# A change to a kernel

A Trainium2 kernel in Tile for eight cores. Each change is traced through the code before it is run; then its result is given, and at the end why.

## The inputs

From the reference program:

~~~python
kernel_name = 'mk_macaron_d1_jaxref_r8_261d13'
~~~

The reference program's inputs, by name, type and shape, before any split over the cores:

~~~text
L0_attn_resid: bfloat16 [4, 1024, 128]
L0_attn_W_Q: bfloat16 [128, 16, 64]
L0_attn_W_K: bfloat16 [128, 16, 64]
L0_attn_W_V: bfloat16 [128, 16, 64]
L0_attn_W_out: bfloat16 [64, 16, 128]
L0_attn_b_out: bfloat16 [128]
L0_ffn_wqkv: bfloat16 [2, 128, 1536]
L0_ffn_q_scale: bfloat16 [2, 64]
L0_ffn_k_scale: bfloat16 [2, 64]
L0_ffn_wo: bfloat16 [2, 512, 128]
L0_ffn_ln_g: bfloat16 [2, 128]
L0_ffn_ln_b: bfloat16 [2, 128]
L0_ffn_w1: bfloat16 [2, 128, 682]
L0_ffn_b1: bfloat16 [2, 682]
L0_ffn_w2: bfloat16 [2, 341, 128]
L0_ffn_b2: bfloat16 [2, 128]
~~~

## The kernel

This version passes the check below. Parts that the changes do not touch are left out, as marked.

~~~python
import math
import numpy as np
import ml_dtypes
import concourse.bass as bass
import concourse.tile as tile
from concourse import mybir
from concourse.replica_groups import get_cc_xor_peer_info
from concourse.libnrt import (
    get_dma_mask_from_physical,
    logical_to_physical_core_id,
    CoreAddress,
)
BF = mybir.dt.bfloat16
F32 = mybir.dt.float32
AF = mybir.ActivationFunctionType
OP = mybir.AluOpType
ET = mybir.EngineType
T = 580
OFF = 444
HEADS = 8
CHUNKS = [(0, 324), (324, 256)]
TILES = [(0, 68, 0, 68)] + [(4 + 64 * (m - 1), 128, 4 + 64 * m, 64) for m in range(1, 9)]
BLOCKS = [(0, 68)] + [(68 + 128 * i, 128) for i in range(4)]
SHIFT = 20.0
SUM_LO, SUM_HI = 1e-32, 1e32
HT = [(0, 128), (128, 128), (256, 85)]
def input_shard_spec():
    return {}
def _tables():
    half = np.arange(0, 64, 2, dtype=np.float64)
    inv = 1.0 / 10000.0 ** (half / 64)
    t = np.arange(T, dtype=np.float64)
    fr = t[None, :] * inv[:, None]
    base = (half + 0.4 * 64) / (1.4 * 64)
    power = (t - 288) / 32.0
    sc = base[:, None] ** power[None, :]
    c, s = np.cos(fr), np.sin(fr)
    tab = np.stack([c * sc, s * sc, c / sc, s / sc], 0)
    tab = np.tile(tab[:, None], (1, 4, 1, 1)).reshape(4, 128, T)
    return np.ascontiguousarray(tab.transpose(1, 0, 2)).astype(np.float32)
def _fallback(tc, ins, out):
    nc = tc.nc
    I32 = mybir.dt.int32
    V = nc.vector
    AX = mybir.AxisListType.X
    resid = ins["L0_attn_resid"]
    with tc.tile_pool(name="fbc", bufs=1) as cp, tc.tile_pool(name="fbw", bufs=2) as wk, tc.tile_pool(
        name="fbp", bufs=2, space=bass.MemoryType.PSUM
    ) as ps:
# ... lines 50 to 64 left out
        fcs = cp.tile([128, fcat.shape[1]], BF, name="fb_c")
        nc.sync.dma_start(out=fcs[:], in_=fd[:, :])
        IDN, BAND, TRI, FILL = fcs[:, 0:128], fcs[:, 128:384], fcs[:, 384:512], fcs[:, 512:640]
        TAB = fcs[:, 640:1664].rearrange("p (a t d) -> p a t d", a=4, t=8)
        def load(shape, src, name, np_=128):
            tl = cp.tile(shape, BF, name=name)
            nc.sync.dma_start(out=tl[0:np_], in_=src)
            return tl
        wqkv = load([128, 2, 1536], ins["L0_ffn_wqkv"][:, :, :].rearrange("l d n -> d l n"), "f_wqkv")
        w1 = load([128, 2, 682], ins["L0_ffn_w1"][:, :, :].rearrange("l d n -> d l n"), "f_w1")
        wo = cp.tile([128, 2, 4, 128], BF, name="f_wo")
        w2 = cp.tile([128, 2, 3, 128], BF, name="f_w2")
        for l in range(2):
            nc.sync.dma_start(
                out=wo[:, l], in_=ins["L0_ffn_wo"][l, :, :].rearrange("(c p) n -> p c n", p=128)
            )
            nc.sync.dma_start(
# ... lines 82 to 85 left out
        wat = cp.tile([128, 3, 1024], BF, name="f_wat")
        for i, nm in enumerate(("L0_attn_W_Q", "L0_attn_W_K", "L0_attn_W_V")):
            nc.sync.dma_start(out=wat[:, i, :], in_=ins[nm][:, :, :].rearrange("d h k -> d (h k)"))
        wout = cp.tile([128, 8, 128], BF, name="f_wout")
# ... lines 90 to 94 left out
        def row(src, n, name):
            tl = cp.tile([128, n], BF, name=name)
            nc.sync.dma_start(out=tl[:], in_=src.to_broadcast([128, n]))
            return tl
# ... lines 99 to 107 left out
        def p1():
            return ps.tile([128, 512], F32, name="f_p1", tag="f_p1", bufs=4)
        def trans(dst, src, ks):
            pt = p1()[:].bitcast(BF)
            for i, (o, w) in enumerate(ks):
                nc.tensor.transpose(pt[0:w, i * 128 : i * 128 + 128], src[:, o : o + w], IDN)
            for i, (o, w) in enumerate(ks):
                V.tensor_copy(dst[0:w, i, :], pt[0:w, i * 128 : i * 128 + 128])
        def small(n=1):
            return wk.tile([128, n], F32, name=f"f_s{n}", bufs=8)
        def ln(dst, src):
# ... lines 119 to 121 left out
            xc = wk.tile([128, 128], F32, name="f_xc")
            V.tensor_scalar(xc[:], src, m[:], None, OP.add)
            sq = wk.tile([128, 128], F32, name="f_sq")
# ... lines 125 to 131 left out
        def softmax_pv(s, n, vsrc, dst):
# ... lines 133 to 135 left out
            e = wk.tile([128, 1024], BF, name="f_e")
# ... lines 137 to 140 left out
            eT = wk.tile([128, 8, 128], BF, name="f_eT")
            nb = n // 128
            trans(eT, e, [(128 * k, 128) for k in range(nb)])
            z = p1()
            for k in range(nb):
                nc.tensor.matmul(
                    z[:, 0:64], lhsT=eT[:, k, :], rhs=vsrc(k), start=k == 0, stop=k == nb - 1
                )
            V.tensor_scalar(dst, z[:, 0:64], r[:], None, OP.mult)
        def shifted(X):
            S = wk.tile([128, 1032], BF, name="f_S", bufs=1)
            V.memset(S[64:128, 0:1], 0.0)
            for ti in range(8):
                xb = wk.tile([128, 128], BF, name="f_xb")
                V.tensor_copy(xb[:], X[:, ti, :])
                pt = p1()[:].bitcast(BF)
                nc.tensor.transpose(pt[:, 0:128], xb[:], IDN)
                V.tensor_copy(S[0:64, ti * 128 : ti * 128 + 128], pt[0:64, 0:128])
                V.tensor_copy(S[64:128, ti * 128 + 1 : ti * 128 + 129], pt[64:128, 0:128])
            return S
        def layer(X, l):
            S = shifted(X)
            qT = [wk.tile([128, 4, 1024], BF, name=f"f_qT{i}", bufs=1) for i in range(2)]
            v = wk.tile([128, 8, 512], BF, name="f_v", bufs=1)
            for ti in range(8):
                tk = slice(ti * 128, ti * 128 + 128)
                for i in range(3):
# ... lines 168 to 174 left out
                    a = wk.tile([128, 512], F32, name="f_a")
                    b = wk.tile([128, 512], F32, name="f_b")
# ... lines 177 to 189 left out
                    o = wk.tile([128, 512], BF, name="f_o")
# ... lines 191 to 198 left out
            for tq in range(8):
                o = wk.tile([128, 512], BF, name="f_ao")
                k0 = max(tq - 1, 0)
                n = (tq + 1 - k0) * 128
                for h in range(8):
# ... lines 204 to 212 left out
                    s = wk.tile([128, 1024], F32, name="f_sc")
# ... lines 214 to 217 left out
                oT = wk.tile([128, 4, 128], BF, name="f_oT")
                trans(oT, o, [(128 * k, 128) for k in range(4)])
                pt = p1()
                for k in range(4):
                    nc.tensor.matmul(
                        pt[:, 0:128], lhsT=oT[:, k, :], rhs=wo[:, l, k, :], start=k == 0, stop=k == 3
                    )
                V.tensor_tensor(X[:, tq, :], X[:, tq, :], pt[:, 0:128], OP.add)
            S = shifted(X)
            for ti in range(8):
                pt = p1()[:].bitcast(BF)
                nc.tensor.transpose(pt[:, 0:128], S[:, ti * 128 : ti * 128 + 128], IDN)
                hs = wk.tile([128, 128], F32, name="f_hs")
                V.tensor_copy(hs[:], pt[:, 0:128])
                ln(hs[:], hs[:])
                V.tensor_tensor(hs[:], hs[:], lg[l][:], OP.mult)
                hb = wk.tile([128, 128], BF, name="f_hb")
                V.tensor_tensor(hb[:], hs[:], lb[l][:], OP.add)
                hT = wk.tile([128, 1, 128], BF, name="f_hT")
                trans(hT, hb, [(0, 128)])
                ag = []
                for part in range(2):
# ... lines 240 to 247 left out
                    a = wk.tile([128, 341], F32, name=f"f_g{part}")
# ... lines 249 to 251 left out
                gg = wk.tile([128, 341], BF, name="f_gg")
                V.tensor_tensor(gg[:], ag[0][:], ag[1][:], OP.mult)
                gT = wk.tile([128, 3, 128], BF, name="f_gT")
# ... lines 255 to 262 left out
        def ffn(R):
            X = wk.tile([128, 8, 128], F32, name="f_X", bufs=1)
            for ti in range(8):
                ln(X[:, ti, :], R[:, ti, :])
            for l in range(2):
                layer(X, l)
            V.scalar_tensor_tensor(R[:], X[:], 0.5, R[:], OP.mult, OP.add)
        def causal(R):
            xT = wk.tile([128, 8, 128], BF, name="f_xT", bufs=1)
            for ti in range(8):
                xb = wk.tile([128, 128], BF, name="f_xb")
# ... lines 274 to 276 left out
            O = wk.tile([128, 8, 1024], BF, name="f_O", bufs=1)
            v = wk.tile([128, 8, 1024], BF, name="f_cv", bufs=1)
# ... lines 279 to 289 left out
            for j in range(8):
                qk = [wk.tile([128, 1024], BF, name=f"f_cq{i}", bufs=1) for i in range(2)]
# ... lines 292 to 302 left out
                for hh in range(2):
                    h = 2 * j + hh
                    r = slice(64 * hh, 64 * hh + 64)
                    for tq in range(8):
                        n = (tq + 1) * 128
                        s = wk.tile([128, 1024], F32, name="f_sc")
# ... lines 309 to 327 left out
            for tq in range(8):
                oT = wk.tile([128, 8, 128], BF, name="f_eT")
# ... lines 330 to 339 left out
        with tc.For_i(0, 4, 1) as b:
            xb = wk.tile([128, 8, 128], BF, name="f_x", bufs=1)
            nc.sync.dma_start(out=xb[:], in_=rf[bass.ds(b, 1)].squeeze(0))
            R = wk.tile([128, 8, 128], F32, name="f_R", bufs=1)
# ... lines 344 to 347 left out
            yo = wk.tile([128, 8, 128], BF, name="f_y", bufs=1)
            V.tensor_copy(yo[:], R[:])
            nc.sync.dma_start(out=of[bass.ds(b, 1)].squeeze(0), in_=yo[:])
def kernel(tc, ins, outs):
    nc = tc.nc
    A = lambda n: ins[n]
# ... lines 354 to 356 left out
    with ExitStack() as st:
        cp = st.enter_context(tc.tile_pool(name="const", bufs=1))
        wk = st.enter_context(tc.tile_pool(name="work", bufs=2))
        ps = st.enter_context(tc.tile_pool(name="psum", bufs=1, space=bass.MemoryType.PSUM))
        TSET = {AF.Ln: "natural_log_exp_and_others", AF.Exp: "natural_log_exp_and_others",
                AF.Gelu: "gelu_and_others"}
        tstate = {"set": None, "pre": None, "users": []}
        def nosync(inst, to, why):
            tc.add_manual_dep(
                inst.ins,
                to.ins.name,
                mybir.DependencyInfo(
                    mybir.DependencyClass.NoSync, mybir.DependencyReason.DATA
                ),
                reason=why,
            )
# ... lines 373 to 390 left out
        def const_np(eng, arr, name):
            d = nc.inline_tensor(arr.astype(ml_dtypes.bfloat16), name=name)
            t = cp.tile(list(arr.shape), BF, name=name + "_sb")
            eng.dma_start(out=t[:], in_=d[tuple(slice(None) for _ in arr.shape)])
            return t
# ... lines 396 to 416 left out
        sqk = cp.tile([8, 128], BF, name="sqk")
# ... lines 418 to 424 left out
        wqkv = cp.tile([128, 2, 1536], BF, name="wqkv")
        nc.scalar.dma_start(out=wqkv[:, 0, :], in_=A("L0_ffn_wqkv")[0, :, :])
        xt = cp.tile([128, 5, 128], BF, name="xt")
# ... lines 428 to 434 left out
        tabs = cp.tile([128, 4, T], BF, name="tabs")
        nc.sync.dma_start(out=tabs[:], in_=tabd[:, :, :])
        cb_ = const_np(nc.sync, cb, "masks")
        vec = cp.tile([128, 128], BF, name="vec")
        nc.vector.memset(vec[:], 0.0)
        w1 = cp.tile([128, 2, 682], BF, name="w1")
        nc.sync.dma_start(out=w1[:], in_=A("L0_ffn_w1")[:, :, :].rearrange("l d n -> d l n"))
        wo = cp.tile([128, 2, 4, 128], BF, name="wo")
        nc.sync.dma_start(
            out=wo[:], in_=A("L0_ffn_wo")[:, :, :].rearrange("l (c p) n -> p l c n", p=128)
        )
        nc.sync.dma_start(out=vec[0:2, :], in_=A("L0_ffn_ln_g")[:, :])
# ... lines 447 to 456 left out
        w2 = cp.tile([128, 2, 3, 128], BF, name="w2")
# ... lines 458 to 466 left out
        wat = cp.tile([128, 3, 512], BF, name="wat")
# ... lines 468 to 473 left out
        wout = cp.tile([128, 4, 128], BF, name="wout")
# ... lines 475 to 482 left out
        IDN = cc_[:, 0:128]
        CEN = cc_[:, 128:256]
        ONE = cc_[:, 256:384]
        BLK = cc_[:, 384:512]
        TRI = cb_[:, 0:128]
        MKL = cb_[:, 128:640].rearrange("p (r c) -> p r c", r=4)
        MKR = cb_[:, 640:1168].rearrange("p (r c) -> p r c", r=4)
        fc = cp.tile([128, 3], F32, name="fc")
# ... lines 491 to 493 left out
        IHALF = cp.tile([128, 128], BF, name="ihalf")
        def one(tag, name="ps"):
            return ps.tile([128, 512], F32, name=name, tag=tag, bufs=2)
        def sc2(name="sc"):
            return ps.tile([128, 2, 512], F32, name=name, tag="sc", bufs=2)
        def hot(pt, lhsT, rhs, n=128):
            m = lhsT.shape[-1]
            nc.tensor.matmul(
                pt[0:m, 512 - n : 512], lhsT=lhsT, rhs=rhs[:, 0:n], start=False, stop=True,
                skip_group_check=True,
            )
# ... lines 505 to 510 left out
        scol = cp.tile([128, 8], F32, name="scol")
        nc.vector.tensor_copy(scol[:], svt[:, 0:8])
        wqk = cp.tile([128, 2, 2, 2, 2, 4, 32], BF, name="wqk")
        tb = cp.tile([128, 2, 2, 2, 2, T], BF, name="tb")
# ... lines 515 to 543 left out
        col = cp.tile([128, 32], F32, name="col")
        lbb = cp.tile([128, 2], BF, name="lbb")
        LG = lambda l: col[:, l : l + 1]
        B2 = lambda l: col[:, 4 + l : 5 + l]
        BOUT = col[:, 6:7]
        def B1C(l, part, i):
            r = 16 + 2 * l + part if i == 2 else 8 + (l * 2 + part) * 2 + i
            return col[0 : HT[i][1], r : r + 1]
        w1f = cp.tile([128, 2, 682], BF, name="w1f")
        b1c = cp.tile([128, 2, 6], F32, name="b1c")
        w2h = cp.tile([128, 3, 128], BF, name="w2h")
        b2h = cp.tile([128, 1], F32, name="b2h")
        b2row = cp.tile([128, 128], F32, name="b2row")
        b2m = cp.tile([128, 128], BF, name="b2m")
        def late_setup():
            vtb = one("mm")[:].bitcast(BF)
            nc.tensor.transpose(vtb[:, 0:128], vec[:], IDN)
            nc.vector.tensor_copy(col[:], vtb[:, 0:32])
            nc.vector.tensor_copy(lbb[:], vtb[:, 2:4])
            nc.vector.tensor_scalar_mul(IHALF[:], IDN, 0.5)
            for l in range(2):
                nc.vector.tensor_scalar_mul(w1f[:, l, :], w1[:, l, :], LG(l))
                pb = one("mm")
                for part in range(2):
                    for i, (o, n) in enumerate(HT):
                        c = part * 3 + i
                        nc.tensor.matmul(
                            pb[0:n, c : c + 1],
                            lhsT=w1[:, l, part * 341 + o : part * 341 + o + n],
                            rhs=lbb[:, l : l + 1],
                            start=True,
                            stop=True,
                        )
                for part in range(2):
                    for i, (o, n) in enumerate(HT):
                        c = part * 3 + i
                        nc.vector.tensor_tensor(
                            b1c[0:n, l, c : c + 1],
                            pb[0:n, c : c + 1],
                            B1C(l, part, i),
                            OP.add,
                        )
            nc.vector.tensor_scalar_mul(w2h[:, 0:2, :], w2[:, 1, 0:2, :], 0.5)
            nc.vector.tensor_scalar_mul(w2h[0:85, 2, :], w2[0:85, 1, 2, :], 0.5)
            nc.vector.tensor_scalar_mul(b2h[:], B2(1), 0.5)
            nc.vector.tensor_copy(b2m[:], B2(1).to_broadcast([128, 128]))
            pt = one("mm")
            nc.tensor.matmul(pt[:, 0:128], lhsT=b2m[:], rhs=IHALF[:], start=True, stop=True)
            nc.vector.tensor_copy(b2row[:], pt[:, 0:128])
            layer_tables(1)
        vb = [cp.tile([128, 10, 8, 65], BF, name=f"vb{i}") for i in range(2)]
        for v in vb:
            nc.gpsimd.memset(v[:, :, :, 64:65], 1.0)
        NREC = 32
        recs = cp.tile([128, NREC, 8], F32, name="recs")
        nc.gpsimd.memset(recs[:], 1.0)
        recn = [0]
        def ln_T(src, dst, n):
            pt = one("mm")
            nc.tensor.matmul(pt[:, :n], lhsT=CEN, rhs=src, start=True, stop=True)
            hot(pt, CEN, src)
            sq = wk.tile([128, 512], BF, name="lnsq")
            actf(sq[:, :n], pt[:, :n], AF.Square)
            pv = one("mm")
            nc.tensor.matmul(pv[:, :n], lhsT=ONE, rhs=sq[:, :n], start=True, stop=True)
            hot(pv, ONE, sq)
            rs = wk.tile([128, 512], F32, name="lnlv")
            actf(rs[:, :n], pv[:, :n], AF.Ln, bias=fc[:, 0:1])
            actf(rs[:, :n], rs[:, :n], AF.Exp, scale=-0.5)
            nc.vector.tensor_tensor(dst, pt[:, :n], rs[:, :n], OP.mult)
        def skew(S, X, c0, n):
            nc.vector.tensor_copy(S[0:64, c0 : c0 + n], X[0:64, c0 : c0 + n])
            nc.vector.tensor_copy(S[64:128, c0 + 1 : c0 + 1 + n], X[64:128, c0 : c0 + n])
        def newS(name):
            S = wk.tile([128, T + 2], BF, name=name, bufs=2)
            nc.vector.memset(S[64:128, 0:1], 0.0)
            return S
        def qkv_chunk(l, S, ci, rot):
            v = vb[l]
            c0, n = CHUNKS[ci]
            cs = slice(c0, c0 + n)
            raw = wk.tile([128, 2, 2, 2, 324], BF, name="raw", tag="raw", bufs=2)
            sq = wk.tile([128, 2, 2, 2, 324], BF, name="sq", tag="sq", bufs=1)
            for qk in range(2):
                lnb = wk.tile([128, 2, 324], F32, name="lnb", bufs=2)
                rn = wk.tile([128, 2, 324], BF, name="rn", bufs=2)
                for g in range(2):
                    for half in range(2):
                        pt = one("qa")
                        nc.tensor.matmul(
                            pt[:, :n],
                            lhsT=wqk[:, l, qk, g, half, :, :].rearrange("p h d -> p (h d)"),
                            rhs=S[:, cs],
                            start=True,
                            stop=True,
                        )
                        hot(pt, wqk[:, l, qk, g, half, :, :].rearrange("p h d -> p (h d)"), S[:, cs])
                        actf(sq[:, qk, g, half, :n], pt[:, :n], AF.Square)
                        actf(raw[:, qk, g, half, :n], pt[:, :n], AF.Copy)
                for g in range(2):
                    pt = one("qa")
                    for half in range(2):
                        nc.tensor.matmul(
                            pt[:, :n],
                            lhsT=BLK,
                            rhs=sq[:, qk, g, half, :n],
                            start=half == 0,
                            stop=half == 1,
                        )
                    hot(pt, BLK, sq[:, qk, g, 0, :])
                    actf(lnb[:, g, :n], pt[:, :n], AF.Ln, scale=float(2**17))
                actf(rn[:, :, :n], lnb[:, :, :n], AF.Exp, scale=-0.5, bias=fc[:, 1:2])
                nc.vector.tensor_scalar_min(rn[:, :, :n], rn[:, :, :n], 1e12)
                for g in range(2):
                    R = rot[:, qk, g, :, cs]
                    uu = wk.tile([128, 2, 324], BF, name="u", bufs=4)
                    nc.vector.tensor_tensor(
                        uu[:, :, :n], raw[:, qk, g, ::-1, :n], tb[:, l, qk, 1, :, cs], OP.mult
                    )
                    nc.vector.tensor_tensor(
                        R, raw[:, qk, g, :, :n], tb[:, l, qk, 0, :, cs], OP.mult
                    )
                    nc.gpsimd.tensor_tensor(R, R, uu[:, :, :n], OP.add)
                    nc.vector.tensor_tensor(
                        R,
                        R,
                        rn[:, g, :n].unsqueeze(1).to_broadcast([128, 2, n]),
                        OP.mult,
                    )
            for m in (0, 2, 4) if ci == 0 else (6, 8):
                k0, nk, q0, nq = TILES[m]
                pt = one("qa")
                nc.tensor.matmul(
                    pt[0:nk, :],
                    lhsT=S[:, k0 : k0 + nk],
                    rhs=wqkv[:, l, 1024:1536],
                    start=True,
                    stop=True,
                )
                src = pt[0:nk, :].rearrange("p (h d) -> p h d", h=8)
                if m in (2, 6):
                    actf(v[0:nk, m, :, 0:64], src, AF.Copy)
                else:
                    nc.vector.tensor_copy(v[0:nk, m, :, 0:64], src)
            if ci == 0:
                nc.sync.dma_start(out=v[0:64, 1], in_=v[4:68, 0])
                nc.sync.dma_start(out=v[64:128, 1:5:2], in_=v[0:64, 2:6:2])
                nc.sync.dma_start(out=v[0:64, 3], in_=v[64:128, 2])
            else:
                nc.sync.dma_start(out=v[0:64, 5:9:2], in_=v[64:128, 4:8:2])
                nc.sync.dma_start(out=v[64:128, 5:9:2], in_=v[0:64, 6:10:2])
        def win_chunk(l, X, ci, rot, X2, S2):
            v = vb[l]
            c0, n = CHUNKS[ci]
            cs = slice(c0, c0 + n)
            tl = [m for m in range(9) if c0 <= TILES[m][2] < c0 + n]
            w0 = 68 if ci == 0 else 0
            pbs = []
            for g in range(2):
                scs = [sc2("sc") for _ in range(2)]
                for rr in range(4):
                    for h in range(4):
                        nc.tensor.matmul(
                            scs[h // 2][:, h % 2, w0 : w0 + 256].rearrange("p (w c) -> p w c", c=64),
                            lhsT=MKL[32 * h : 32 * h + 32, rr, :],
                            rhs=MKR[32 * h : 32 * h + 32, rr, 0:64]
                            .unsqueeze(1)
                            .to_broadcast([32, 4, 64]),
                            start=rr == 0,
                            stop=False,
                            skip_group_check=True,
                            tile_position=(32 * h, 0),
                        )
                if ci == 0:
                    for rr in range(3):
                        for h in range(4):
                            nc.tensor.matmul(
                                scs[h // 2][0:68, h % 2, 0:68],
                                lhsT=MKL[32 * h : 32 * h + 32, rr, 0:68],
                                rhs=MKR[32 * h : 32 * h + 32, rr, 64:132],
                                start=False,
                                stop=False,
                                skip_group_check=True,
                                tile_position=(32 * h, 0),
                            )
                for m in tl:
                    k0, nk, q0, nq = TILES[m]
                    o = q0 - c0
                    for half in range(2):
                        for h in range(4):
                            nc.tensor.matmul(
                                scs[h // 2][0:nk, h % 2, o : o + nq],
                                lhsT=rot[32 * h : 32 * h + 32, 1, g, half, k0 : k0 + nk],
                                rhs=rot[32 * h : 32 * h + 32, 0, g, half, q0 : q0 + nq],
                                start=False,
                                stop=half == 1,
                                skip_group_check=True,
                                tile_position=(32 * h, 0),
                            )
                pb = wk.tile([128, 4, 324], BF, name="pb", tag="pb", bufs=4)
                for x in range(2):
                    if ci == 0:
                        actf(pb[0:68, 2 * x : 2 * x + 2, 0:68], scs[x][0:68, :, 0:68], AF.Exp)
                    actf(
                        pb[:, 2 * x : 2 * x + 2, w0 : w0 + 256], scs[x][:, :, w0 : w0 + 256], AF.Exp
                    )
                pbs.append(pb)
            zT = wk.tile([128, 4, 324], BF, name="zT", bufs=2)
            bl = [b for b in BLOCKS if c0 <= b[0] < c0 + n]
            zs = []
            for b0, nb in bl:
                z = sc2("z")
                zs.append(z)
                ml = [m for m in tl if b0 <= TILES[m][2] < b0 + nb]
                for h in range(8):
                    for m in ml:
                        k0, nk, q0, nq = TILES[m]
                        nc.tensor.matmul(
                            z[q0 - b0 : q0 - b0 + nq, h // 4, (h % 4) * 65 : (h % 4) * 65 + 65],
                            lhsT=pbs[h // 4][0:nk, h % 4, q0 - c0 : q0 - c0 + nq],
                            rhs=v[0:nk, m, h, :],
                            start=True,
                            stop=True,
                        )
            for (b0, nb), z in zip(bl, zs):
                zv = z[0:nb, :, 0:260].rearrange("p g (h d) -> p g h d", h=4)
                rc = recs[0:nb, recn[0], :].rearrange("p (g h) -> p g h", g=2)
                recn[0] += 1
                nc.vector.reciprocal(rc, zv[:, :, :, 64])
                zn = wk.tile([128, 512], BF, name="zn", bufs=3)
                for g in range(2):
                    nc.vector.tensor_tensor(
                        zn[0:nb, g * 256 : g * 256 + 256].rearrange("p (h d) -> p h d", h=4),
                        zv[:, g, :, 0:64],
                        rc[:, g, :].unsqueeze(2).to_broadcast([nb, 4, 64]),
                        OP.mult,
                    )
                tp = sc2("tp")[:, 0, :]
                tpb = tp.bitcast(BF)
                for j in range(4):
                    nc.tensor.transpose(
                        tpb[:, j * 128 : j * 128 + nb],
                        zn[0:nb, j * 128 : j * 128 + 128],
                        cc_[0:nb, 0:nb],
                    )
                nc.vector.tensor_copy(
                    zT[:, :, b0 - c0 : b0 - c0 + nb],
                    tpb[:, 0:512].rearrange("p (j c) -> p j c", j=4)[:, :, 0:nb],
                )
            po = sc2("po")[:, 0, :]
            for j in range(4):
                nc.tensor.matmul(
                    po[:, :n], lhsT=wo[:, l, j, :], rhs=zT[:, j, :n], start=j == 0, stop=j == 3
                )
            nc.vector.tensor_tensor(X2[:, cs], po[:, :n], X[:, cs], OP.add)
            skew(S2, X2, c0, n)
        def glu_chunk(l, hn, ci):
            c0, n = CHUNKS[ci]
            ga = wk.tile([128, 3, 324], BF, name="ga", bufs=2)
            for i, (o, m) in enumerate(HT):
                if l == 1 and ci == 1 and i == 1:
                    wide = sc2("gl2")
                    pts = [wide[:, 0, :], wide[:, 1, :]]
                else:
                    pts = [one("mm") for _ in range(2)]
                for part in (1, 0):
                    nc.tensor.matmul(
                        pts[part][0:m, :n],
                        lhsT=w1f[:, l, part * 341 + o : part * 341 + o + m],
                        rhs=hn[:, :n],
                        start=True,
                        stop=True,
                    )
                    hot(pts[part], w1f[:, l, part * 341 + o : part * 341 + o + m], hn)
                gl = wk.tile([128, 324], BF, name="gl", bufs=3)
                actf(gl[0:m, :n], pts[1][0:m, :n], AF.Gelu, bias=b1c[0:m, l, 3 + i : 4 + i])
                nc.vector.scalar_tensor_tensor(
                    ga[0:m, i, :n],
                    pts[0][0:m, :n],
                    b1c[0:m, l, i : i + 1],
                    gl[0:m, :n],
                    OP.add,
                    OP.mult,
                )
            return ga
        def ffn(xT, final, hooks):
            X = wk.tile([128, T], BF, name="X0", tag="X0", bufs=2)
            S = newS("S0")
            rots = [wk.tile([128, 2, 2, 2, T], BF, name="rot", tag="rot", bufs=2)]
            res = y if final else x1
            def lnin(ci):
                c0, n = CHUNKS[ci]
                ln_T(xT[:, c0 : c0 + n], X[:, c0 : c0 + n], n)
                skew(S, X, c0, n)
            def lnmid(S2, ci):
                c0, n = CHUNKS[ci]
                hn = wk.tile([128, 324], BF, name="hn", bufs=2)
                ln_T(S2[:, c0 : c0 + n], hn[:, :n], n)
                return hn
            def out0(ga, ci, X2, X3, S3):
                c0, n = CHUNKS[ci]
                po = one("mm", "po")
                for i, (o, m) in enumerate(HT):
                    nc.tensor.matmul(
                        po[:, :n], lhsT=w2[0:m, 0, i, :], rhs=ga[0:m, i, :n], start=i == 0, stop=i == 2
                    )
                nc.vector.scalar_tensor_tensor(
                    X3[:, c0 : c0 + n], po[:, :n], B2(0), X2[:, c0 : c0 + n], OP.add, OP.add
                )
                skew(S3, X3, c0, n)
            def out1(ga, ci, X2):
                c0, n = CHUNKS[ci]
                if not final:
                    po = one("qa", "po")
                    nc.tensor.matmul(
                        po[:, :n], lhsT=IHALF[:], rhs=X2[:, c0 : c0 + n], start=True, stop=False
                    )
                    for i, (o, m) in enumerate(HT):
                        nc.tensor.matmul(
                            po[:, :n], lhsT=w2h[0:m, i, :], rhs=ga[0:m, i, :n], start=False, stop=i == 2
                        )
                    nc.vector.scalar_tensor_tensor(
                        res[:, c0 : c0 + n], po[:, :n], b2h[:], xT[:, c0 : c0 + n], OP.add, OP.add
                    )
                    return
                def tok(pos, sls):
                    for k, (po, sl) in enumerate(zip(pos, sls)):
                        nc.tensor.matmul(
                            po, lhsT=X2[:, sl], rhs=IHALF[:], start=k == 0, stop=False,
                            skip_group_check=True,
                        )
                        nc.tensor.matmul(
                            po, lhsT=xT[:, sl], rhs=IDN, start=False, stop=False, skip_group_check=True
                        )
                    for i, (o, m) in enumerate(HT):
                        for po, sl in zip(pos, sls):
                            gs = slice(sl.start - c0, sl.stop - c0, sl.step)
                            nc.tensor.matmul(
                                po, lhsT=ga[0:m, i, gs], rhs=w2h[0:m, i, :], start=False, stop=i == 2,
                                skip_group_check=True,
                            )
                if ci == 0:
                    po = one("qa", "po")
                    tok([po[0:68, 0:128]], [slice(0, 68, 1)])
                    nc.vector.tensor_tensor(res[0:68, 0:128], po[0:68, 0:128], b2row[0:68, :], OP.add)
                p0 = 64 * ci
                po = one("qa", "po")
                b0 = 68 + 256 * ci
                tok(
                    [po[p0 : p0 + 64, k * 128 : k * 128 + 128] for k in range(4)],
                    [slice(b0 + k, b0 + k + 253, 4) for k in range(4)],
                )
                nc.vector.tensor_tensor(
                    res[p0 : p0 + 64, 128:640].rearrange("p (k d) -> p k d", k=4),
                    po[p0 : p0 + 64, :].rearrange("p (k d) -> p k d", k=4),
                    b2row[p0 : p0 + 64, :].unsqueeze(1).to_broadcast([64, 4, 128]),
                    OP.add,
                )
            yield
            lnin(0)
            yield
            qkv_chunk(0, S, 0, rots[0])
            yield
            lnin(1)
            hooks.get("setup", lambda: None)()
            for l in range(2):
                X2 = wk.tile([128, T], BF, name="X2", tag="X2", bufs=2)
                S2 = newS("S2")
                if l == 0:
                    X3 = wk.tile([128, T], BF, name="X3", bufs=1)
                    S3 = newS("S3")
                win_chunk(l, X, 0, rots[l], X2, S2)
                hn = lnmid(S2, 0)
                qkv_chunk(l, S, 1, rots[l])
                if l == 1:
                    win_chunk(l, X, 1, rots[l], X2, S2)
                ga = glu_chunk(l, hn, 0)
                if l == 0:
                    out0(ga, 0, X2, X3, S3)
                    win_chunk(l, X, 1, rots[l], X2, S2)
                    hn = lnmid(S2, 1)
                else:
                    hn = lnmid(S2, 1)
                    out1(ga, 0, X2)
                    hooks.get("out0", lambda: None)()
                if l == 0:
                    rots.append(wk.tile([128, 2, 2, 2, T], BF, name="rot", tag="rot", bufs=2))
                    qkv_chunk(1, S3, 0, rots[1])
                ga = glu_chunk(l, hn, 1)
                if l == 1:
                    hooks.get("check", lambda: None)()
                if l == 0:
                    out0(ga, 1, X2, X3, S3)
                    X, S = X3, S3
                else:
                    out1(ga, 1, X2)
                    hooks.get("out1", lambda: None)()
                    hooks.get("early", lambda: None)()
        layer_tables(0)
        xT = cp.tile([128, T], BF, name="xT")
        tp = one("mm", "tp")
        tpb = tp.bitcast(BF)
        for bi, (b0, nb) in enumerate(BLOCKS):
            nc.tensor.transpose(tpb[:, b0 : b0 + nb], xt[0:nb, bi, :], cc_[0:nb, 0:nb])
        nc.vector.tensor_copy(xT[:], tpb[:, 0:T])
        xg = cp.tile([128, 1024], BF, name="xg")
        pr = cp.tile([128, T], BF, name="pr")
        yg = cp.tile([128, 8, 642], BF, name="yg")
        nc.gpsimd.memset(yg[:], 0.0)
        x1 = cp.tile([128, T], BF, name="x1")
        y = yg[:, 0, :]
        grp = [list(range(8))]
        cc = st.enter_context(
            tc.collective(replica_groups=grp, shared_outs=[xg[:], pr[:], yg[:]], sems=6)
        )
        def pair_send(sem, even, odd, acquire, keep):
            for arm in tc.SwitchCoreId([ET.Pool], n=512):
                pi = get_cc_xor_peer_info(arm.logical, 1, node_id_4=arm.node_id_4)
                src, dst = even if arm.logical % 2 == 0 else odd
                cc.remote_dma(
                    dst,
                    src,
                    remote_sem=cc.sems[sem],
                    pid=pi.peer_pid,
                    routing_id=pi.peer_routing_id,
                    dma_engine_mask=pi.peer_dma_mask,
                )
                if keep:
                    nc.gpsimd.tensor_copy(dst, src)
                inc = bin(pi.peer_dma_mask).count("1")
            cc.wait_inc(cc.sems[sem], inc, acquire=acquire)
        xn = cp.tile([128, 1024], BF, name="xn")
        QT = cp.tile([128, 4, 1024], BF, name="QT")
        pp = cp.tile([128, 1024], BF, name="pp")
        va = vb[1]
        turn = [0]
        def evac(dst, src):
            turn[0] += 1
            if turn[0] % 2:
                actf(dst, src, AF.Copy)
            else:
                nc.vector.tensor_copy(dst, src)
        KTl = []
        def lnx(segs):
            for c0, n in segs:
                ln_T(xg[:, c0 : c0 + n], xn[:, c0 : c0 + n], n)
        def proj(segs, kts):
            if not KTl:
                KTl.append(wk.tile([128, 4, 1024], BF, name="KT", tag="rot", bufs=2))
            for j in range(4):
                for i, dst in ((0, QT), (1, KTl[0])):
                    for c0, n in segs:
                        pt = one("qa")
                        nc.tensor.matmul(
                            pt[:, :n],
# ... lines 999 to 1002 left out
                        )
                        hot(pt, wat[:, i, j * 128 : j * 128 + 128], xn[:, c0 : c0 + n])
                        evac(dst[:, j, c0 : c0 + n], pt[:, :n])
            for kt in kts:
# ... lines 1007 to 1015 left out
        GROUPS = [(0, 4), (4, 2), (6, 2)]
        znts = {}
        def heads(gi, j):
            qt0, nqt = GROUPS[gi]
            if j == 0:
                znts[gi] = wk.tile([128, 4, 512], BF, name="znt", bufs=1)
            znt = znts[gi]
            KT = KTl[0]
# ... lines 1024 to 1031 left out
            for pk in packs:
# ... lines 1033 to 1046 left out
                pe = wk.tile([128, 2, 512], BF, name="pe", tag="pb", bufs=4)
                actf(pe[:, :, :o], sct[:, :, :o], AF.Exp, scale=0.125, bias=fc[:, 2:3])
                for (kt, qs, n), oo in zip(pk, offs):
                    if kt >= qt0:
                        nc.vector.tensor_tensor(
# ... lines 1052 to 1055 left out
                        )
                for (kt, qs, n), oo in zip(pk, offs):
                    for hh in range(2):
                        for qt in range(qs, qt0 + nqt):
# ... lines 1060 to 1079 left out
        def finish(gi):
            qt0, nqt = GROUPS[gi]
            znt = znts[gi]
            zT = wk.tile([128, 4, 512], BF, name="zTa", bufs=1)
            for qt in range(nqt):
                tpb = one("qa", "tp")[:].bitcast(BF)
                for j in range(4):
                    nc.tensor.transpose(
                        tpb[:, j * 128 : j * 128 + 128], znt[:, qt, j * 128 : j * 128 + 128], IDN
                    )
                nc.vector.tensor_copy(
                    zT[:, :, qt * 128 : qt * 128 + 128],
                    tpb[:, 0:512].rearrange("p (j c) -> p j c", j=4),
                )
            po = one("qa", "po")
            n = nqt * 128
            for j in range(4):
                nc.tensor.matmul(
                    po[:, :n], lhsT=wout[:, j, :], rhs=zT[:, j, :n], start=j == 0, stop=j == 3
                )
            nc.vector.tensor_copy(pp[:, qt0 * 128 : qt0 * 128 + n], po[:, :n])
        x2T = cp.tile([128, T], BF, name="x2T")
        def x2_chunk(ci):
            c0, n = CHUNKS[ci]
            own = wk.tile([128, 324], F32, name="own", bufs=1)
            o = nc.snap(hf * OFF + c0)
            nc.vector.scalar_tensor_tensor(
                own[:, :n], xg[:, bass.ds(o, n)], BOUT, pp[:, bass.ds(o, n)], OP.add, OP.add
            )
            nc.vector.tensor_tensor(x2T[:, c0 : c0 + n], own[:, :n], pr[:, c0 : c0 + n], OP.add)
# ... lines 1110 to 1134 left out
        guard = cp.tile([128, 8], F32, name="guard")
        def in_range(r0, r1, c):
            hi = wk.tile([128, NREC, 8], BF, name="chk", bufs=1)
            h, r = hi[:, r0:r1, :], recs[:, r0:r1, :]
            nc.vector.tensor_scalar(h, r, 1.0 / SUM_LO, None, OP.is_le)
            nc.vector.scalar_tensor_tensor(h, r, 1.0 / SUM_HI, h, OP.is_ge, OP.mult)
            nc.vector.tensor_reduce(
                guard[:, c : c + 1], h.rearrange("p a b -> p (a b)"), mybir.AxisListType.X, OP.min
            )
        def check_sums():
            in_range(NREC - 2, NREC, 1)
            bad = wk.tile([128, 1], BF, name="bad", bufs=1)
            nc.vector.tensor_tensor(guard[:, 2:3], guard[:, 0:1], guard[:, 1:2], OP.mult)
            nc.vector.tensor_scalar(bad[:], guard[:, 2:3], -1.0, 1.0, OP.mult, OP.add)
            pt = one("mm")
            nc.tensor.matmul(pt[:, 0:1], lhsT=ONE, rhs=bad[:], start=True, stop=True)
            nc.vector.tensor_copy(y[96:128, 640:641], pt[96:128, 0:1])
# ... lines 1152 to 1176 left out
        def store(eng, t0, n, p0, p1, s0):
            eng.dma_start(
                out=out[:, t0 : t0 + n, :].rearrange("b (p k) d -> p b (k d)", k=4),
                in_=yg[p0:p1, s0:8:2, 128:640],
            )
        def send0():
            in_range(0, NREC - 2, 0)
            gather(4, [(slice(0, 68), slice(0, 128)), (slice(0, 64), slice(128, 640))])
            nc.sync.dma_start(
                out=out[:, 0:68, :].rearrange("b p d -> p b d"), in_=yg[0:68, 0:8:2, 0:128]
            )
            store(nc.sync, 68, 256, 0, 64, 0)
            store(nc.sync, 576, 192, 16, 64, 1)
        def send1():
            gather(5, [(slice(64, 128), slice(128, 642))])
            store(nc.sync, 324, 252, 64, 127, 0)
            store(nc.scalar, 768, 256, 64, 128, 1)
# ... lines 1194 to 1236 left out
~~~

## The check

Each version is built for the chip and then run in the instruction-level simulator with its race detector on. The run must end, and the outputs must be finite and agree with the reference within bounds. A version can fail by a data race, a semaphore race, a deadlock, NaN or inf, wrong values, a read of memory that it has not written, or a refusal by the build. The simulator fills memory that was never written with NaN and refuses most reads of bytes that still belong to an earlier tile. Tile gives a tile its slot at its first write; tiles of one tag take their slots in the order in which the code first writes them, while other ready work may be reordered; a deadlock over slots is found when the kernel is built.

## Change 1, to the kernel above

~~~diff
--- before.py
+++ after.py
@@ -751,6 +751,7 @@
             zT = wk.tile([128, 4, 324], BF, name="zT", bufs=2)
             bl = [b for b in BLOCKS if c0 <= b[0] < c0 + n]
             zs = []
+            zsrc = wo[:, l].rearrange("p j d -> p (j d)")
             for b0, nb in bl:
                 z = sc2("z")
                 zs.append(z)
@@ -765,6 +766,8 @@
                             start=True,
                             stop=True,
                         )
+            for z in zs:
+                hot(z[:, 0, :], IDN, zsrc[:, 0:248], 248)
             for (b0, nb), z in zip(bl, zs):
                 zv = z[0:nb, :, 0:260].rearrange("p g (h d) -> p g h d", h=4)
                 rc = recs[0:nb, recn[0], :].rearrange("p (g h) -> p g h", g=2)
@@ -795,6 +798,8 @@
                 nc.tensor.matmul(
                     po[:, :n], lhsT=wo[:, l, j, :], rhs=zT[:, j, :n], start=j == 0, stop=j == 3
                 )
+            for j in range(2):
+                hot(po, wo[:, l, 3, :], zT[:, 3, :], 128)
             nc.vector.tensor_tensor(X2[:, cs], po[:, :n], X[:, cs], OP.add)
             skew(S2, X2, c0, n)
         def glu_chunk(l, hn, ci):
~~~

### Trace

1. The diff, hunk by hunk.
- Hunk 1 names `zsrc`, a [128, 512] bf16 view of `wo[:, l]`. It allocates nothing.
- Hunk 2 adds, after all z matmuls, one `hot` per z tile (PSUM tag `sc`, first bank of two). `lhsT=IDN`, 248 columns.
- Hunk 3 adds two `hot` calls on `po` (tag `sc`, first bank), with `rhs=zT[:, 3, :]` and n = 128.

2. Are the operands written and legal? `wo[:, l]` is [128, 4, 128], filled by the load into `wo[:]`, so `zsrc[:, 0:248]` is loaded data. `IDN` is `cc_[:, 0:128]`, which existing transposes use; its load is among the unprinted lines. `hot` gives m = 128 and writes `pt[0:128, 264:512]`. That is 248 fp32 inside one 2 KiB bank, with bf16 operands at K = 128. The matmul is legal.

3. Does the z `hot` overlap live z columns? Heads 0 to 3 write `(h % 4) * 65` up to column 259 of bank 0, and `zv` reads `z[0:nb, :, 0:260]`. The filler starts at 264. With `start=False` it clears no bits, and sums and numerators stay intact.

4. Can the slots lock? For ci = 0, `bl` is (0,68), (68,128), (196,128): z0, z1 and z2 over two `sc` slots. z2 cannot be first written until z0 or z1 is released, which for z0 needs the DVE reads of z0. Those now follow `hot(z0)`, which stands after z2's matmuls in the code. Is that a cycle? `hot(z0)` is not a first write of any tile; it needs only z0's matmuls and loaded constants. Such ready work may be reordered ahead of the blocked z2. It then frees z0 through the reciprocal and the two multiplies. z1 goes the same way. No cycle is forced, though TensorE must now pass a blocked TensorE instruction, which this loop did not need before. For ci = 1 there are two z tiles, so nothing blocks.

5. Which bytes does the z `hot` accumulate onto? Middle block (68,128): m = 1 writes partitions 0:64 and m = 2 writes 64:128, all `start=True`. All four quadrants of the bank have bits cleared, and columns 264:512 are never set afterwards, so the filler overwrites. Block (196,128) and both ci = 1 blocks behave alike.

6. First block (0,68): only m = 0, `TILES[0] = (0, 68, 0, 68)`. The z matmuls write partitions 0:68. The Trainium skill's PSUM page says a starting matmul clears bits over the bank for the 32-partition quadrants it writes; 68 partitions round up to 0:96. Quadrant 3, partitions 96:128, is not cleared. The filler writes 0:128. What bits does quadrant 3 hold?

7. Before z0, both `sc` slots held group g = 1's `scs`. For ci = 0, `w0 = 68`; the mask matmuls write `scs[h // 2][:, h % 2, 68:324]` over 128 partitions, `start=rr == 0`. That clears each bank, then sets columns 68:324 in all quadrants; score matmuls add there. Whichever slot z0 takes, quadrant 3 enters with bits set on 68:324.

8. So `hot(z0)` meets set bits at partitions 96:128, columns 264:324. By the PSUM page it adds there: it reads the old score tile's values, which z0 never wrote. Columns 324:512 have clear bits and are overwritten. Does any line write z0's partitions 96:128 before it? No: `z[q0 - b0 : q0 - b0 + nq, ...]` stops at 68. The existing printed `hot` calls match their starting matmul's partitions, such as m = 85 in `glu_chunk`. This one exceeds its own.

9. Do those sums reach an output? `zv` takes `z[0:68, :, 0:260]`. The next `sc` tile's reads lie in columns its own starting matmuls cover. Values would stay right. The fault is the accumulating read itself, of bytes still belonging to the earlier tile.

10. Hunk 3: `po[:, :n]` uses at most columns 0:324; fillers write 384:512. The j = 0 start clears the bank over 128 partitions, so the first filler overwrites and the second adds to its own tile's data. `zT[:, 3, 0:128]` is covered by the block copies (0:68, 68:196 for ci = 0; 0:128 for ci = 1). The read of `po` follows under Tile's bank ordering. This closes.

11. Weighing: the slot order of step 4 probably closes. Step 8 happens on every schedule, in the first `win_chunk` with ci = 0. What is uncertain is whether the check counts a PSUM accumulation as a read of stale bytes; if not, the result is harmless. The likelier forecast is a refusal for reading another tile's data.

Verdict before the run: it reads memory that it has not written, or goes out of bounds (chance of passing: 40 in 100).

### Result

The version read memory that it had not written, or went out of bounds.

~~~text
concourse.bass_interp.WorkerFailure: Worker process crashed during simulation: 1 (exit code 1), 2 (exit code 1), 3 (exit code 1), 4 (exit code 1), 5 (exit code 1), 6 (exit code 1), 7 (exit code 1), 8 (exit code 1)
Worker 1 raised RuntimeError: Attempt to read data for psum tensor z_663 (id: 30) accessed memory that's potentially conflicting with
- sc_587 (line 498, id: 28)
(The other workers' errors are in this exception's `raised`, and on stderr.)
~~~

## Trying a fix

Step 8 found it. `z_663` is the z tile of block (0, 68), `sc_587` the earlier score tile (allocated at line 498) whose bytes `hot` adds onto at partitions 96:128. The filler must stay within the `nb` partitions its block's matmuls start; the `po` fillers already match theirs.

~~~diff
--- before.py
+++ after.py
@@ -767,6 +767,6 @@
                             stop=True,
                         )
-            for z in zs:
-                hot(z[:, 0, :], IDN, zsrc[:, 0:248], 248)
+            for (b0, nb), z in zip(bl, zs):
+                hot(z[:, 0, :], IDN[:, 0:nb], zsrc[:, 0:248], 248)
             for (b0, nb), z in zip(bl, zs):
                 zv = z[0:nb, :, 0:260].rearrange("p g (h d) -> p g h d", h=4)
~~~

With m = `nb`, the first block's filler writes partitions 0:68, whose bank bits the z matmuls have cleared, so it overwrites columns 264:512. The other blocks keep 128 covered partitions. No tile or first write is added, and the failing version already built, so slot order should hold. The remaining risk is a second fault behind the stopped simulation, such as at the `po` fillers; their bytes are covered by the j = 0 start. Chance of passing: 90 in 100.

The patched version passed the check.

The run confirms that fillers kept to `nb` partitions pass the check, and that no second fault lay behind the stopped simulation; the patched version was not run on a chip. The patch cures the fault: the accumulate onto 96:128 is gone. It adds no order and gives up only 60 filler partitions in block (0, 68). The text before the run says that the filler must stay within `nb` partitions, which is stricter than the rule: 68 partitions round up to three quadrants, so by the bits a filler on 0:96 would overwrite as well. That width was not run. The `po` fillers passed only together with this hunk.

## Why change 1 failed

By the Trainium skill's PSUM page, a starting matmul clears the written-bits of its bank on the whole 32-partition quadrants that it writes, and a matmul with `start=False` adds where a bit is still set. Before the change no filler touched a z tile, and each printed `hot` took the same `lhsT` width as its tile's starting matmul.

On a chip (not run) the bad sums land where `z[0:nb, :, 0:260]` never reads, and the later `sc` tiles whose matmuls are printed clear the bank's bits before they write what they read; the matmuls in `heads` are left out. By the code and that page, only the checker objects.

The trace in hindsight. Steps 6 to 8 decided it and hold, and step 9 rightly found no affected output.

The result settles step 11's doubt: the simulator does refuse an accumulate onto an earlier tile's bytes. It also settles step 4, because simulation began, so the build found no slot deadlock with the fillers after the loop; the patched version keeps that order. The fillers on `po` of step 10 stay in the patched version as well. Step 2 left the load of `IDN` to unprinted lines, and nothing turned on it.

To carry over. When a filler matmul with `start=False` is added to a PSUM tile, compare its output partitions (the width of `lhsT`) with the quadrants that the tile's own starting matmuls cover, for the smallest block too. Free columns alone do not make the write safe.
